# A change to a kernel

A Trainium2 kernel in raw Bass. Each change is traced through the code before it is run; then its result is given, and at the end why.

## The inputs

From the reference program:

~~~python
kernel_name = 'mk_vit_tower_d1_tok_img2048_r4_a6f3b7'
~~~

The reference program's inputs, by name, type and shape:

~~~text
x: float32 [16, 192, 64, 2]
L0_tok_log_dt: float32 [192]
L0_tok_B_ri: float32 [192, 64, 2]
L0_tok_inv_A_real: float32 [192, 64]
L0_tok_A_imag: float32 [192, 64]
L0_attn_weight_qkv: float32 [3072, 512]
L0_attn_weight_proj: float32 [512, 2048]
L0_ffn_router_weight: float32 [64, 512]
L0_ffn_router_bias: float32 [64]
L0_ffn_expert_bias: float32 [64, 512]
~~~

## The kernel

This version passes the check below. Parts that the changes do not touch are left out, as marked.

~~~python
from contextlib import ExitStack
import numpy as np
import concourse.bass as bass
from concourse import mybir
F32 = mybir.dt.float32
F16 = mybir.dt.float16
I32 = mybir.dt.int32
ALU = mybir.AluOpType
ACT = mybir.ActivationFunctionType
AX_X = mybir.AxisListType.X
RMAX = bass.bass_isa.ReduceOp.max
P = 128
BATCH, SEQ, MODES = 16, 192, 64
HID = 512
NKV, QPG, D = 4, 4, 128
NH = NKV * QPG
GROUP = QPG + 2
KT = HID // P
PAIRS = BATCH // 2
PT = 2 * SEQ
TT = PT // P
S0, S1 = P, SEQ - P
EXPERTS, TOP_K = 64, 8
EPS = 1e-5
NK_, NA, NJ = 16, HID // P, 8
NKA = NK_ + NA
NTAB = NKA + NJ
TAB_H = 32
CH = 8
CPG, NCH = TAB_H // CH, SEQ // CH
STORE_H = 16
BANK_H = 4
HHALF = SEQ // 2
X_SCALE = 2.0 ** 10
W_SCALE = 2.0 ** 14
QKV_STORE = 2.0 ** 9
P_SCALE = 2.0 ** 14
QKV_EVAC = QKV_STORE / (X_SCALE * W_SCALE)
OUT_EVAC = 1.0 / P_SCALE
NORM_FLOOR = 2.0 ** -60
MASKED = -1e30
ROUND = 1.5 * 2.0 ** 23
TWO_PI = 6.283185
# ... lines 44 to 47 left out
C_L = C_M1 + SEQ
C_OFF = C_L + NTAB
C_HALF = C_OFF + NTAB
C_ONE = C_HALF + 3
NCONST = C_ONE + 1
# ... lines 53 to 65 left out
RING = 5
def padded(g, prev, nxt):
    return prev and nxt and g < NKV - 1
# ... lines 69 to 89 left out
def body_tasks(prev, nxt):
    return [t for g in range(NKV) for t in slot_tasks(g, prev, nxt)]
TASKS = {
# ... lines 93 to 98 left out
SEGMENTS = list(TASKS)
ON_SCALAR = ("A", "V", "T", "D", "XX")
INDEX = {seg: {t: i for i, t in enumerate(ts)} for seg, ts in TASKS.items()}
SCALAR_INDEX = {seg: {t: i for i, t in enumerate([t for t in ts if t[0] in ON_SCALAR])} for seg, ts in TASKS.items()}
class Where:
    def __init__(self, seg, p):
        self.seg, self.p = seg, p
        self.prev = seg in ("mid", "last")
        self.next = seg in ("first", "mid")
class Signal:
    def __init__(self, sem, lead=0, first=0, mid=0, last=0, tail=0):
        self.sem = sem
        self.n = dict(lead=lead, first=first, mid=mid, last=last, tail=tail)
    def at(self, w, k):
        n, i = self.n, SEGMENTS.index(w.seg)
        before = sum(n[s] * (PAIRS - 2 if s == "mid" else 1) for s in SEGMENTS[:i])
        if w.seg != "mid":
            return before + k
        return w.p * n["mid"] + (before - n["mid"] + k)
def count(f):
    return {seg: f(seg) for seg in SEGMENTS}
def await_(eng, signal, w, k):
    v = signal.at(w, k)
    if not (isinstance(v, int) and v <= 0):
        eng.wait_ge(signal.sem, v)
def await_apart(eng, signal, w, k, spare):
    await_(eng, signal, w, k)
    if not isinstance(w.p, int):
        eng.sem_inc(spare, 1)
def vit_tower(nc, x, log_dt, b_ri, inv_a_real, a_imag, w_qkv, w_proj, r_weight, r_bias, e_bias, const, out):
    with ExitStack() as ctx:
        def sb(name, shape, dt=F32, c=ctx):
            return c.enter_context(nc.sbuf_tensor(name, shape, dt))
        def sem(name):
            return ctx.enter_context(nc.semaphore(name))
        h_dram = nc.dram_tensor("h_tokens", (BATCH * SEQ, HID), F32, kind="Internal").ap()
        out_rows = out.rearrange("c s l -> (c s) l")
        bank = [ctx.enter_context(nc.psum_tensor(f"bank{i}", [P, 512], F32)) for i in range(8)]
# ... lines 137 to 148 left out
        alpha, beta = wsc[:, 8:9], wsc[:, 10:11]
        one = ExitStack()
        G = sb("G", [P, 2, BATCH, SEQ], c=one)
        ht = sb("ht", [P, 2, STORE_H, P], c=one)
        x_a = ht[0:HHALF, :, :, :].rearrange("p i h b -> p (i h b)").rearrange("p (c s d m) -> p c s d m", c=BATCH // 2, s=2, d=2)
        phase_t = sb("phase_t", [P, TAB_H, NTAB], c=one)
        decay_t = sb("decay_t", [P, TAB_H, NTAB], c=one)
        sin_t = sb("sin_t", [P, 2, TAB_H, NTAB], c=one)
        cos_t = sb("cos_t", [P, 2, TAB_H, NTAB], c=one)
        pf_i = sb("pf_i", [P, 2, TAB_H, NA], c=one)
        pg = sb("pg", [P, 4, TAB_H, NA], c=one)
        ur = sb("ur", [P, SEQ], c=one)
        re = sb("re", [P, SEQ], c=one)
        fr = sb("fr", [P, SEQ], c=one)
        fi = sb("fi", [P, SEQ], c=one)
        junk = sb("junk", [P, 1024], F16, c=one)
        r_in = sb("r_in", [EXPERTS, HID], c=one)
        par = ExitStack()
        x_b = sb("x_b", [HHALF, BATCH // 2, 2, 2, 2 * MODES], c=par)
        par_in = sb("par_in", [HHALF, 2, 2, 2, MODES], c=par)
        b_in = sb("b_in", [HHALF, 2, 2, 2 * MODES], c=par)
        el = sb("el", [P, 2, SEQ], c=par)
        ev = sb("ev", [P, 4, 2, SEQ], c=par)
        pw = sb("pw", [P, 15, SEQ], c=par)
        bw = sb("bw", [P, 8, SEQ], c=par)
        par.close()
        QA = sb("QA", [P, 2, CH, NJ, NK_], c=one)
        QB = sb("QB", [P, 2, CH, NJ, NK_], c=one)
        CP = sb("CP", [P, 2, CH, NA, BATCH], c=one)
        CB = sb("CB", [P, 2, CH, NA, BATCH], c=one)
        one.close()
        results, weights = bank[0:3], bank[3:5]
        cos_j = bank[5][:, :].rearrange("p (i h j) -> p i h j", i=2, h=TAB_H)
        pf_r = bank[6][:, 0:2 * TAB_H * NA].rearrange("p (i h a) -> p i h a", i=2, h=TAB_H)
        CA = bank[7][:, :].rearrange("p (h a c) -> p h a c", h=CH, a=NA)
        H = sb("H", [P, TT, HID])
# ... lines 185 to 192 left out
        V = sb("V", [P, 2, TT, NKV * D], F16)
# ... lines 194 to 217 left out
        exps_made, norm_in, a_inverse, b_over_a, exp_less_one = (
            sem(s) for s in ("exps_made", "norm_in", "a_inverse", "b_over_a", "exp_less_one"))
        b_made = sem("b_made")
        decay_arg, decay, phase = sem("decay_arg"), sem("decay"), sem("phase")
        sines, cosines, sin_made, cos_made = (sem(s) for s in ("sines", "cosines", "sin_made", "cos_made"))
        cb_made, qb_made, cp_made = sem("cb_made"), sem("qb_made"), sem("cp_made")
# ... lines 224 to 253 left out
        LEAD, FIRST, LAST, TAIL = Where("lead", 0), Where("first", 0), Where("last", PAIRS - 1), Where("tail", PAIRS)
        def banks_of(w, g, b2, r2):
            return 1 + (b2 == 1 and r2 == 1 and padded(g, w.prev, w.next))
        def bodies(eng, lead, body, tail):
            lead(LEAD)
            body(FIRST)
            with eng.Fori(1, PAIRS - 1) as p:
                body(Where("mid", p))
            body(LAST)
            tail(TAIL)
        NG = NCH // CPG
        GT = 2 + BATCH
        W_TASKS = [("q", j) for j in range(NKV * GROUP)] + [("p", j, e) for j in range(KT) for e in range(0, NH, 4)]
        SQ_EACH, ROOTS = 3, 7
        NORM_MAX = ROOTS + 1
        W_FROM, W_EACH = ROOTS + 2, 3
        ARGS, SINES, SQUARED, POWERS = 0, 1, 2, 3
        BEHIND = 1
        def w_tasks(c):
            n = len(W_TASKS)
            return range(min(n, max(0, c - W_FROM) * W_EACH), min(n, max(0, c + 1 - W_FROM) * W_EACH))
        def head_pieces(part, j):
            if j < QPG:
                first = qT[:, part, :, j * S0:(j + 1) * S0]
                rest = qT[:, part, :, QPG * S0 + j * S1:QPG * S0 + (j + 1) * S1]
            else:
                first, rest = kT[:, part, :, 0:S0], kT[:, part, :, S0:SEQ]
            return [(first, lambda b: b[:, 0:2 * S0].rearrange("p (b s) -> p b s", b=2)),
                    (rest, lambda b: b[:, 2 * S0:PT].rearrange("p (b s) -> p b s", b=2))]
        def token_pieces(part, j):
            def piece(at, start, n):
                return (xT[:, part, :, at:at + n], lambda b: b[:, :].rearrange("p (k s) -> p k s", k=KT)[:, :, start:start + n])
            if j == 0:
                return [piece(0, 0, P)]
            if j == 1:
                return [piece(2 * S0, 0, S1), piece(S0, S1, P - S1)]
            return [piece(S0 + P - S1, 0, S1), piece(2 * S0 + S1, S1, S1)]
        def probs_out(part, i):
            if i < 2:
                return PT0[:, part, i, :, 0:S0]
            if i == 2:
                return PT0[:, part].rearrange("p b h s -> p (b h) s")[:, :, S0:SEQ]
            return PT1[:, part, :, :]
        def probs_in(b, i):
            if i < 2:
                return b[:, :].rearrange("p (h s) -> p h s", h=QPG)
            if i == 2:
                return b[:, :].rearrange("p (h s) -> p h s", h=2 * QPG)
            return b[:, 0:2 * P].rearrange("p (h s) -> p h s", h=QPG)
        def in_table(c):
            return c // CPG % 2, slice(CH * (c % CPG), CH * (c % CPG + 1))
        def j_of(t):
            return t.unsqueeze(3).broadcast_to([P, CH, NJ, NK_])
        def k_of(t):
            return t.unsqueeze(2).broadcast_to([P, CH, NJ, NK_])
        def g_of(r, c):
            return G[:, r, :, CH * c:CH * (c + 1)].rearrange("p c h -> p h c").unsqueeze(2).broadcast_to([P, CH, NA, BATCH])
        def a_of(t):
            return t.unsqueeze(3).broadcast_to([P, CH, NA, BATCH])
        def by_channel(v, g, n):
            return v[:, TAB_H * g:TAB_H * (g + 1)].unsqueeze(2).broadcast_to([P, TAB_H, n])
        def by_column(c0):
            return cst[:, c0:c0 + NTAB].unsqueeze(1).broadcast_to([P, TAB_H, NTAB])
        @block.sync
# ... lines 318 to 341 left out
            def load_h(w, q):
                sp.dma_start(H[:, :, :], h_dram[bass.ds(q * PT, PT), :].rearrange("(t p) l -> p t l", p=P)).then_inc(h_in.sem, 16)
            def lead(w):
                for i in range(2):
                    sp.wait_ge(ht_stored[i], 16 * NA * (SEQ // STORE_H // 2))
                load_h(w, 0)
            def body(w):
                if w.next:
                    await_(sp, xn_ready, w, 0)
                    load_h(w, w.p + 1)
                if w.prev:
                    await_(sp, acc_free, w, TT)
                sp.dma_start(Hr[:, :, :], h_dram[bass.ds(w.p * PT, PT), :].rearrange("(t p) l -> p t l", p=P)).then_inc(hr_in.sem, 16)
                if w.prev:
                    store_out(w, w.p - 1)
            def store_out(w, q):
                await_(sp, out_ready, w, 1)
                sp.dma_start(out_rows[bass.ds(q * PT, PT), :].rearrange("(t p) l -> p t l", p=P),
                             z[:, :, :]).then_inc(out_stored.sem, 16)
            def tail(w):
                store_out(w, PAIRS - 1)
                await_(sp, out_stored, w, 16)
            bodies(sp, lead, body, tail)
        @block.tensor
        def _(pe):
            pe.wait_ge(const_in, 16)
            na, nb = [0], [0]
            def bank_a():
                if na[0] >= len(results):
                    pe.wait_ge(a_free, na[0] - len(results) + 1)
                na[0] += 1
                return results[(na[0] - 1) % len(results)]
            def bank_b():
                if nb[0] >= len(weights):
                    pe.wait_ge(b_free, nb[0] - len(weights) + 1)
                nb[0] += 1
                return weights[(nb[0] - 1) % len(weights)]
# ... lines 379 to 431 left out
            def take(w, task):
                i = INDEX[w.seg][task]
                await_(pe, free, w, i + 1 - RING)
                return ring_bank[(ring_start(w) + i) % RING]
            def ready(w, task):
                await_(pe, free, w, INDEX[w.seg][task] + 1)
            def split_product(b, pairs_, rhs_of, lhs_of, last=True):
                n = len(pairs_)
                for i, t in enumerate(pairs_):
                    for c, (l, r) in enumerate(((0, 0), (0, 1), (1, 0))):
                        mm = pe.matmul(b, lhs_of(t, l), rhs_of(t, r), start=(i == 0 and c == 0),
                                       stop=(last and i == n - 1 and c == 2))
                return mm
            def xx(w):
                for j in range(TT):
                    await_(pe, xn_ready, w, j + 1)
                    b = take(w, ("XX", j))
                    for k in range(KT):
                        mm = pe.transpose(b[:, k * P:(k + 1) * P], xn[:, j, k * P:(k + 1) * P], ident)
                    mm.then_inc(full.sem, 1)
            def project(w, u, x_task):
                if x_task is not None:
                    ready(*x_task)
                for j in range(QPG + 1):
                    b = take(w, ("A", u, j))
                    row = GROUP * (u % NKV) + j
                    split_product(b[:, 0:PT], range(KT), lambda t, r: xT[:, r, t, :],
                                  lambda t, l: wq[:, row, l, t, :]).then_inc(full.sem, 1)
            def values(w):
                for t in range(TT):
                    b = take(w, ("V", t))
                    split_product(b[:, :], range(KT), lambda k, r: wq[:, QPG + 1::GROUP, r, k, :],
                                  lambda k, l: xT[:, l, k, t * P:(t + 1) * P]).then_inc(full.sem, 1)
# ... lines 465 to 495 left out
            def turn_z(w):
                for j in range(TT):
                    await_(pe, z_ready, w, j + 1)
                    b = take(w, ("Z", j))
                    for k in range(KT):
                        mm = pe.transpose(b[:, k * P:(k + 1) * P], z[:, j, k * P:(k + 1) * P], ident)
                    mm.then_inc(full.sem, 1)
            def logits(w):
                ready(w, ("Z", TT - 1))
                b = take(w, ("LG",))
                for j in range(TT):
                    for k in range(KT):
                        mm = pe.matmul(b[:, j * EXPERTS:(j + 1) * EXPERTS], zT[:, j, k, :], rwT[:, k, :],
                                       start=(k == 0), stop=(k == KT - 1))
                mm.then_inc(full.sem, 1)
            def turn_weights(w):
                b = take(w, ("WT",))
                await_apart(pe, w_ready, w, 1, pe_passed)
                for j in range(TT):
                    mm = pe.transpose(b[0:EXPERTS, j * P:(j + 1) * P], lg[:, 0, j, :], ident)
                mm.then_inc(full.sem, 1)
            def experts(w):
                ready(w, ("WT",))
                for j in range(TT):
                    b = take(w, ("EB", j))
                    pe.matmul(b[:, :], wT[:, j, :], eb[:, :], start=True, stop=True).then_inc(full.sem, 1)
            def lead(w):
                xx(w)
                project(w, 0, (w, ("XX", TT - 1)))
            def body(w):
                for g in range(NKV):
                    if g == 0:
                        if w.seg == "first":
                            await_(pe, free, LEAD, INDEX["lead"][("A", 0, QPG)] + 1)
                        elif w.seg == "mid":
                            await_(pe, free, w, INDEX["mid"][("A", NKV, QPG)] + 1 - len(TASKS["mid"]))
                        else:
                            await_(pe, free, w, INDEX["mid"][("A", NKV, QPG)] + 1 - len(TASKS["mid"]))
                    else:
                        ready(w, ("A", g, QPG))
# ... lines 536 to 540 left out
                    if g == 0 and w.prev:
                        await_(pe, free, w, INDEX["mid"][("D", NKV - 1, 1, 1)] + 1 - len(TASKS["mid"]))
                    if g > 0 or w.prev:
                        output_group(w, (g - 1) % NKV, (0, 1) if g > 0 else (0,))
# ... lines 545 to 572 left out
            def output_group(w, g, tiles):
                if g < NKV - 1:
                    ready(w, ("D", g, 1, 1))
                for j in tiles:
                    if g == 0 and w.prev:
                        await_(pe, acc_free, w, j + 1)
                    for h in range(QPG):
                        for c, (l, r) in enumerate(((0, 0), (0, 1), (1, 0))):
                            mm = pe.matmul(acc[j][:, :], oT[:, l, h, j * P:(j + 1) * P], wp[:, :, g * QPG + h, r, :],
                                           start=(g == 0 and h == 0 and c == 0), stop=(g == NKV - 1 and h == QPG - 1 and c == 2))
                    if g == NKV - 1:
                        mm.then_inc(acc_full.sem, 1)
            def tail(w):
                await_(pe, free, LAST, INDEX["last"][("D", NKV - 1, 1, 1)] + 1)
                output_group(w, NKV - 1, range(TT))
                turn_z(w)
                logits(w)
                turn_weights(w)
                experts(w)
            bodies(pe, lead, body, tail)
        @block.scalar
        def _(act):
            na = [0]
            def bank_a():
                na[0] += 1
                act.wait_ge(a_full, na[0])
                return results[(na[0] - 1) % len(results)]
            def cp(out_, in_):
                return act.activation(out_, in_, ACT.Copy)
            b = bank_a()
            cp(pw[:, 0, :], b[:, 0:SEQ])
            cp(el[:, 1, :], b[:, SEQ:2 * SEQ]).then_inc(a_free, 1)
            b = bank_a()
            cp(pw[:, 1:3, :], b[:, 0:2 * SEQ].rearrange("p (k h) -> p k h", k=2)).then_inc(a_free, 1)
            def moduli(g):
                act.wait_ge(decay_arg, g + 1)
                act.activation(decay_t[:, :, :], decay_t[:, :, :], ACT.Exp).then_inc(decay, 1)
            def sine_values(g):
                i = g % 2
                if g >= 2:
                    act.wait_ge(qb_made, CPG * (g - 1))
                    act.wait_ge(cp_made, CPG * (g - 1))
                act.wait_ge(phase, g + 1)
                act.activation(cos_t[:, i], phase_t[:, :, :], ACT.Sin, scale=TWO_PI / 2).then_inc(act1, 1)
                act.activation(sin_t[:, i, :, 0:NKA], phase_t[:, :, 0:NKA], ACT.Sin, scale=TWO_PI)
                act.activation(sin_t[:, i, :, NKA:], phase_t[:, :, NKA:], ACT.Sin, scale=-TWO_PI).then_inc(sines, 1)
            def cosine_values(g):
                i = g % 2
                act.wait_ge(act1, 2 * g + 1)
                act.activation(cos_t[:, i], cos_t[:, i], ACT.Square).then_inc(act1, 1)
                act.wait_ge(act1, 2 * g + 2)
                act.activation(cos_t[:, i], cos_t[:, i], ACT.Identity, scale=-2.0, bias=cst[:, C_ONE:C_ONE + 1]).then_inc(cosines, 1)
            for c in range(0, BATCH, 2):
                for r in range(2):
# ... lines 627 to 629 left out
            act.wait_ge(trig_in, 1)
            act.activation(pw[:, 6, :], re[:, :], ACT.Tanh, scale=0.5).then_inc(trig, 1)
            act.activation(pw[:, 7, :], pw[:, 5, :], ACT.Sin, scale=TWO_PI).then_inc(trig, 1)
            act.activation(pw[:, 8, :], pw[:, 5, :], ACT.Sin, scale=TWO_PI / 2).then_inc(trig, 1)
            moduli(0)
            sine_values(0)
# ... lines 636 to 638 left out
            n_sq = [0]
            def square(n):
                for i in range(n_sq[0], min(20, n_sq[0] + n)):
                    if i == 0:
                        act.wait_ge(wq_loaded, 16)
                    if i == 12:
                        act.wait_ge(wp_loaded, 16)
                    src = wq_flat[:, i * 1024:(i + 1) * 1024] if i < 12 else wp_flat[:, (i - 12) * 1024:(i - 11) * 1024]
                    if i:
                        act.wait_ge(squares, i)
                    act.activation(junk[:, :], src, ACT.Square, scale=2.0 ** -7, accum_out=sq[:, i:i + 1]).then_inc(squares, 1)
                n_sq[0] += n
            def table_part(c):
                g = c // CPG + 1
                if g < NG:
                    if c % CPG == ARGS:
                        moduli(g)
                    if c % CPG == SINES:
                        sine_values(g)
                    if c % CPG == SQUARED:
                        cosine_values(g)
            for c in range(BEHIND):
                table_part(c)
            for c in range(NCH):
                table_part(c + BEHIND)
                if c < ROOTS:
                    square(SQ_EACH)
                if c == ROOTS:
                    act.wait_ge(norms, 1)
                    act.activation(wsc[:, 2:4], wsc[:, 0:2], ACT.Sqrt, scale=2.0 ** 14).then_inc(roots, 1)
                store, h0 = divmod(CH * c, STORE_H)
                if h0 == 0 and store >= 2:
                    act.wait_ge(ht_stored[store % 2], 16 * NA * (store // 2))
                for h in range(h0, h0 + CH, BANK_H):
# ... lines 673 to 675 left out
                    for t in w_tasks(c)[:1] if h == h0 else w_tasks(c)[1:]:
# ... lines 677 to 682 left out
                        else:
                            hi = wp[:, W_TASKS[t][1], W_TASKS[t][2]:W_TASKS[t][2] + 4, 0, :]
                        act.activation(hi, src, ACT.Copy, scale=s_q if W_TASKS[t][0] == "q" else s_p).then_inc(b_hi, 1)
            act.preload_act_table(ACT.Exp)
            def copy_part(w, task, pieces, scale=1.0):
                i = INDEX[w.seg][task]
                await_(act, full, w, i + 1)
                b = ring_bank[(ring_start(w) + i) % RING]
                for out_, in_of in pieces:
                    ins = act.activation(out_, in_of(b), ACT.Copy, scale=scale)
                ins.then_inc(part_hi.sem, 1)
            def project(w, u):
                for j in range(QPG + 1):
                    copy_part(w, ("A", u, j), head_pieces(0, j), QKV_EVAC)
            def xx(w):
                for j in range(TT):
                    copy_part(w, ("XX", j), token_pieces(0, j), X_SCALE)
            def lead(w):
                xx(w)
                project(w, 0)
            def router_exp(w):
                await_(act, lg_in, w, 1)
                act.activation(lg[:, 1], lg[:, 0], ACT.Exp).then_inc(lg_exp.sem, 1)
            def body(w):
                for g in range(NKV):
# ... lines 708 to 731 left out
        def _(pool):
            npool = [0]
            def own(ins):
                npool[0] += 1
                ins.then_inc(pool1, 1)
                pool.wait_ge(pool1, npool[0])
            def decay_args(g):
                if g:
                    pool.wait_ge(sin_made, g)
                    pool.wait_ge(cos_made, g)
                pool.tensor_tensor(decay_t[:, :, :], by_channel(re, g, NTAB), by_column(C_L), ALU.mult).then_inc(decay_arg, 1)
            def table(g):
                i = g % 2
                pool.wait_ge(decay, g + 1)
                pool.wait_ge(sines, g + 1)
                own(pool.tensor_tensor(sin_t[:, i], sin_t[:, i], decay_t[:, :, :], ALU.mult))
                pool.tensor_tensor(pg[:, 2], sin_t[:, i, :, NK_:NKA], by_channel(fr, g, NA), ALU.mult).then_inc(sin_made, 1)
                pool.wait_ge(cos_made, g + 1)
                own(pool.tensor_tensor(pg[:, 3], cos_t[:, i, :, NK_:NKA], by_channel(fi, g, NA), ALU.mult))
                pool.wait_ge(sin_made, g + 1)
                own(pool.tensor_tensor(pf_i[:, i], pg[:, 2], pg[:, 3], ALU.add))
            pool.wait_ge(const_in, 16)
            pool.wait_ge(exps_made, 1)
            pool.wait_ge(a_free, 2)
            a_im, b_re, b_im = (pw[:, i, :] for i in range(3))
            a_re = ev[:, 2, 1, :]
            pool.tensor_tensor(bw[:, 4, :], a_re, a_re, ALU.mult)
            own(pool.tensor_tensor(bw[:, 5, :], a_im, a_im, ALU.mult))
            pool.tensor_tensor(bw[:, 0, :], bw[:, 4, :], bw[:, 5, :], ALU.add).then_inc(norm_in, 1)
            pool.tensor_tensor(bw[:, 2, :], b_im, a_im, ALU.mult)
            own(pool.tensor_tensor(bw[:, 3, :], b_re, a_re, ALU.mult))
            own(pool.tensor_tensor(bw[:, 6, :], bw[:, 2, :], bw[:, 3, :], ALU.subtract))
            pool.tensor_tensor(bw[:, 4, :], b_re, a_im, ALU.mult)
            own(pool.tensor_tensor(bw[:, 5, :], b_im, a_re, ALU.mult))
            own(pool.tensor_tensor(bw[:, 7, :], bw[:, 4, :], bw[:, 5, :], ALU.add))
            pool.wait_ge(trig_in, 1)
            decay_args(0)
            pool.wait_ge(a_inverse, 1)
            pool.tensor_tensor(bw[:, 2, :], bw[:, 6, :], bw[:, 1, :], ALU.mult)
            own(pool.tensor_tensor(bw[:, 3, :], bw[:, 7, :], bw[:, 1, :], ALU.mult))
            pool.sem_inc(b_over_a, 1)
            pool.wait_ge(exp_less_one, 1)
            pool.tensor_tensor(bw[:, 4, :], pw[:, 14, :], bw[:, 2, :], ALU.mult)
            own(pool.tensor_tensor(bw[:, 5, :], pw[:, 13, :], bw[:, 3, :], ALU.mult))
            pool.tensor_tensor(fi[:, :], bw[:, 4, :], bw[:, 5, :], ALU.subtract).then_inc(b_made, 1)
            pool.wait_ge(b_made, 2)
            table(0)
            for c in range(NCH):
                g = c // CPG
                if c % CPG == ARGS and g + 1 < NG:
                    decay_args(g + 1)
                if c % CPG == POWERS and g + 1 < NG:
                    table(g + 1)
                if c == NORM_MAX:
                    pool.wait_ge(roots, 1)
                    pool.partition_all_reduce(wsc[:, 4:6], wsc[:, 2:4], P, RMAX).then_inc(norm_max, 1)
                i, hs = in_table(c)
                if c == 0:
                    pool.wait_ge(a_free, GT)
                if c >= 2:
                    pool.wait_ge(cp_made, c - 1)
                    pool.wait_ge(a_full, GT + CH // BANK_H * (c - 1))
                pool.tensor_tensor(CB[:, c % 2], g_of(1, c), a_of(pf_i[:, i, hs]), ALU.mult).then_inc(cb_made, 1)
                pool.tensor_tensor(QB[:, c % 2], j_of(sin_t[:, i, hs, NKA:]), k_of(sin_t[:, i, hs, 0:NK_]), ALU.mult).then_inc(qb_made, 1)
            def normalise(w, g):
                for b2 in range(2):
                    await_(pool, recips, w, 2 * g + b2 + 1)
                    pool.tensor_tensor(P0[:, b2], P0[:, b2], rec[:, b2, 0:QPG].unsqueeze(2).broadcast_to([P, QPG, S0]), ALU.mult)
                    r1 = rec[:, b2, QPG:6].unsqueeze(2)
                    pool.tensor_tensor(P1[:, :, b2, 0:S0], P1[:, :, b2, 0:S0], r1.broadcast_to([P, 2, S0]), ALU.mult)
                    pool.tensor_tensor(P2[:, :, b2], P1[:, :, b2, S0:SEQ], r1.broadcast_to([P, 2, S1]), ALU.mult).then_inc(probs.sem, 1)
            def root(w, which, var, done):
                await_(pool, var, w, 1)
                pool.tensor_tensor(rstd[:, which, 1], rstd[:, which, 0], cst[:, C_HALF:C_HALF + TT], ALU.pow).then_inc(done.sem, 1)
            def body(w):
                for g in range(NKV):
                    normalise(w, g)
                    if g == 1 and w.prev:
                        root(w, 1, f_var, f_rstd)
                    if g == 1 and w.next:
                        root(w, 0, x_var, x_rstd)
            bodies(pool, lambda w: root(w, 0, x_var, x_rstd), body, lambda w: root(w, 1, f_var, f_rstd))
        @block.vector
        def _(dve):
            nd = [0]
            def own(ins):
                nd[0] += 1
                ins.then_inc(dve1, 1)
                dve.wait_ge(dve1, nd[0])
            def tt(o, a, b, op):
                own(dve.tensor_tensor(o, a, b, op))
            def ts(o, a, s1, s2, op0, op1):
                own(dve.tensor_scalar(o, a, s1, s2, op0, op1))
            def stt(o, a, s, b, op0, op1):
                own(dve.scalar_tensor_tensor(out=o, in0=a, scalar=s, in1=b, op0=op0, op1=op1))
            def low_weights(t):
                dve.wait_ge(b_hi, t + 1)
                task = W_TASKS[t]
                src = weights[t % len(weights)][:, :].rearrange("p (k d) -> p k d", k=4)
                if task[0] == "q":
                    hi, lo = wq[:, task[1], 0, :, :], wq[:, task[1], 1, :, :]
                else:
                    hi, lo = (wp[:, task[1], task[2]:task[2] + 4, i, :] for i in range(2))
                dve.scalar_tensor_tensor(out=lo, in0=src, scalar=s_q if task[0] == "q" else s_p, in1=hi,
                                         op0=ALU.mult, op1=ALU.subtract).then_inc(b_free, 1)
            dve.wait_ge(par_loaded, 16 * 7)
            dve.wait_ge(a_free, 2)
# ... lines 839 to 848 left out
            own(dve.tensor_scalar(e3.bitcast(I32), e0.bitcast(I32), 23, None, ALU.logical_shift_left, ALU.bypass))
            dve.scalar_tensor_tensor(out=e2, in0=e2, scalar=1.0, in1=e3, op0=ALU.add, op1=ALU.mult).then_inc(exps_made, 1)
            dve.wait_ge(exps_made, 1)
            dt, a = ev[:, 2, 0, :], ev[:, 2, 1, :]
# ... lines 853 to 859 left out
            ts(r(5), r(3), 0.5, None, ALU.mult, ALU.bypass)
            ts(r(4), r(5), ROUND, -ROUND, ALU.add, ALU.add)
            own(dve.tensor_tensor(r(5), r(5), r(4), ALU.subtract))
            dve.tensor_copy(r(4), r(5)).then_inc(trig_in, 1)
            def phases(g):
                if g:
                    dve.wait_ge(cosines, g)
                if g >= 2:
                    dve.wait_ge(cp_made, CPG * (g - 1))
                    dve.wait_ge(qb_made, CPG * (g - 1))
                tt(phase_t[:, :, :], by_channel(ur, g, NTAB), by_column(C_L), ALU.mult)
                tt(phase_t[:, :, :], phase_t[:, :, :], by_column(C_OFF), ALU.add)
                ts(cos_t[:, g % 2], phase_t[:, :, :], ROUND, -ROUND, ALU.add, ALU.add)
                dve.tensor_tensor(phase_t[:, :, :], phase_t[:, :, :], cos_t[:, g % 2], ALU.subtract).then_inc(phase, 1)
            def table(g):
                i = g % 2
                dve.wait_ge(decay, g + 1)
                dve.wait_ge(cosines, g + 1)
                own(dve.tensor_tensor(cos_t[:, i, :, 0:NKA], cos_t[:, i, :, 0:NKA], decay_t[:, :, 0:NKA], ALU.mult))
                dve.tensor_tensor(cos_j[:, i], cos_t[:, i, :, NKA:], decay_t[:, :, NKA:], ALU.mult).then_inc(cos_made, 1)
                tt(pg[:, 0], cos_t[:, i, :, NK_:NKA], by_channel(fr, g, NA), ALU.mult)
                dve.wait_ge(sin_made, g + 1)
                tt(pg[:, 1], sin_t[:, i, :, NK_:NKA], by_channel(fi, g, NA), ALU.mult)
                tt(pf_r[:, i], pg[:, 0], pg[:, 1], ALU.subtract)
            phases(0)
            dve.wait_ge(norm_in, 1)
            ts(bw[:, 0, :], bw[:, 0, :], 0.5, None, ALU.mult, ALU.bypass)
            dve.reciprocal(bw[:, 1, :], bw[:, 0, :]).then_inc(a_inverse, 1)
            dve.wait_ge(trig, 3)
            t_, sy, qy = r(6), r(7), r(8)
            ts(r(9), t_, -1.0, 1.0, ALU.mult, ALU.add)
            own(dve.reciprocal(r(10), r(9)))
            stt(r(9), t_, 2.0, r(10), ALU.mult, ALU.mult)
            tt(r(10), qy, qy, ALU.mult)
# ... lines 894 to 896 left out
            ts(r(13), r(12), -1.0, 1.0, ALU.mult, ALU.add)
            stt(r(14), r(9), 1.0, r(11), ALU.add, ALU.mult)
            tt(r(13), r(13), r(9), ALU.mult)
            dve.tensor_tensor(r(13), r(13), r(12), ALU.subtract).then_inc(exp_less_one, 1)
            dve.wait_ge(exp_less_one, 1)
            dve.wait_ge(b_over_a, 1)
            tt(r(10), r(13), bw[:, 2, :], ALU.mult)
            tt(r(11), r(14), bw[:, 3, :], ALU.mult)
            dve.tensor_tensor(fr[:, :], r(10), r(11), ALU.add).then_inc(b_made, 1)
            dve.wait_ge(b_made, 2)
            table(0)
            for c in range(NCH):
                g = c // CPG
                i, hs = in_table(c)
                for t in w_tasks(c - 2)[2:] if c >= 2 else ():
                    low_weights(t)
                if c % CPG == ARGS and g + 1 < NG:
                    phases(g + 1)
                if c % CPG == POWERS and g + 1 < NG:
                    table(g + 1)
                if c == ROOTS:
                    dve.wait_ge(squares, 20)
                    own(dve.tensor_reduce(wsc[:, 0:1], sq[:, 0:12], AX_X, ALU.add))
                    own(dve.tensor_reduce(wsc[:, 1:2], sq[:, 12:20], AX_X, ALU.add))
                    dve.tensor_scalar(wsc[:, 0:2], wsc[:, 0:2], NORM_FLOOR, None, ALU.max, ALU.bypass).then_inc(norms, 1)
                if c == W_FROM:
                    dve.wait_ge(norm_max, 1)
# ... lines 924 to 935 left out
                if c:
                    dve.wait_ge(cp_made, c)
                own(dve.tensor_tensor(CA, g_of(0, c), a_of(pf_r[:, i, hs]), ALU.mult))
                dve.tensor_tensor(QA[:, c % 2], j_of(cos_j[:, i, hs]), k_of(cos_t[:, i, hs, 0:NK_]), ALU.mult)
                for t in w_tasks(c - 1)[:1] if c else ():
                    low_weights(t)
                dve.wait_ge(cb_made, c + 1)
                dve.tensor_tensor(CP[:, c % 2], CA, CB[:, c % 2], ALU.subtract).then_inc(cp_made, 1)
                for t in w_tasks(c - 1)[1:2] if c else ():
                    low_weights(t)
# ... lines 946 to 948 left out
            dve.wait_ge(b_full, t + 1)
            dve.tensor_copy(rwT[:, :, :], weights[t % len(weights)][:, 0:KT * EXPERTS].rearrange("p (k e) -> p k e", k=KT)).then_inc(b_free, 1)
            steps = [0]
            def step(w, ins, apart=False):
                steps[0] += 1
                ins.then_inc(vec.sem, 1)
                if apart:
                    await_apart(dve, vec, w, steps[0], dve_passed)
                else:
                    await_(dve, vec, w, steps[0])
            def of(w, task):
                i = INDEX[w.seg][task]
                return ring_bank[(ring_start(w) + i) % RING]
            def low_part(w, task, pieces, hi_pieces, scale, banks=1):
                await_(dve, part_hi, w, SCALAR_INDEX[w.seg][task] + 1)
                for (lo, in_of), (hi, _) in zip(pieces, hi_pieces):
                    ins = dve.scalar_tensor_tensor(out=lo, in0=in_of(of(w, task)), scalar=scale, in1=hi,
                                                   op0=ALU.mult, op1=ALU.subtract)
                ins.then_inc(free.sem, banks)
            def h_stats(w):
                await_apart(dve, h_in, w, 16, dve_passed)
                for j in range(TT):
                    ins = dve.bn_stats(stat[:, 0, j, 0:6], H[:, j, :])
                step(w, ins, apart=True)
                normal(w, 0, x_var, vec, steps[0])
            def normal(w, which, var, signal, k):
                await_apart(dve, signal, w, k, dve_passed)
                for j in range(TT):
                    ins = dve.bn_aggr(mv[:, which, j, :], stat[:, which, j, 0:6])
                step(w, ins)
                dve.tensor_scalar(rstd[:, which, 0], mv[:, which, :, 1], EPS, None, ALU.add, ALU.bypass).then_inc(var.sem, 1)
            def x_norm(w):
                await_(dve, x_rstd, w, 1)
                for j in range(TT):
                    dve.tensor_scalar(xn[:, j, :], H[:, j, :], mv[:, 0, j, 0:1], rstd[:, 0, 1, j:j + 1],
                                      ALU.subtract, ALU.mult).then_inc(xn_ready.sem, 1)
            def xx(w):
                for j in range(TT):
                    low_part(w, ("XX", j), token_pieces(1, j), token_pieces(0, j), X_SCALE)
            def project(w, u, j):
                low_part(w, ("A", u, j), head_pieces(1, j), head_pieces(0, j), QKV_EVAC)
            def mask_max(w, g, b2):
# ... lines 991 to 1000 left out
                await_(dve, free, w, INDEX[w.seg][("S", g, b2, 1)] + 1)
                dve.tensor_scalar(nmx[:, b2, :], mx[:, b2, :], wsc[:, 9:10], None, ALU.mult, ALU.bypass).then_inc(neg_max.sem, 1)
            def reciprocals(w, g, b2):
                await_(dve, exps, w, 2 * g + b2 + 1)
                dve.reciprocal(rec[:, b2, :], sums[:, b2, :]).then_inc(recips.sem, 1)
            def residual(w):
                await_(dve, hr_in, w, 0)
                await_(dve, out_ready, w, 0)
                for j in range(TT):
                    await_(dve, acc_full, w, j + 1)
                    dve.scalar_tensor_tensor(out=h2[:, j, :], in0=acc[j][:, :], scalar=beta, in1=Hr[:, j, :],
                                             op0=ALU.mult, op1=ALU.add).then_inc(acc_free.sem, 1)
                for j in range(TT):
                    await_(dve, acc_free, w, j + 1)
                    ins = dve.bn_stats(stat[:, 1, j, 0:6], h2[:, j, :])
                step(w, ins, apart=True)
                normal(w, 1, f_var, vec, steps[0])
            def z_norm(w):
                await_(dve, f_rstd, w, 1)
                await_(dve, out_stored, w, 0)
                for j in range(TT):
                    dve.tensor_scalar(z[:, j, :], h2[:, j, :], mv[:, 1, j, 0:1], rstd[:, 1, 1, j:j + 1],
                                      ALU.subtract, ALU.mult).then_inc(z_ready.sem, 1)
            def z_turned(w):
                for j in range(TT):
                    await_(dve, full, w, INDEX[w.seg][("Z", j)] + 1)
                    dve.tensor_copy(zT[:, j], of(w, ("Z", j))[:, :].rearrange("p (k s) -> p k s", k=KT)).then_inc(free.sem, 1)
            def router_in(w):
                await_(dve, full, w, INDEX[w.seg][("LG",)] + 1)
                dve.tensor_tensor(lg[:, 0], of(w, ("LG",))[:, 0:TT * EXPERTS].rearrange("p (t e) -> p t e", t=TT),
                                  rb[:, :].unsqueeze(1).broadcast_to([P, TT, EXPERTS]), ALU.add).then_inc(free.sem, 1)
                await_(dve, free, w, INDEX[w.seg][("LG",)] + 1)
                step(w, dve.tensor_reduce(small[:, 0, :], lg[:, 0], AX_X, ALU.max))
                dve.tensor_tensor(lg[:, 0], lg[:, 0], small[:, 0, :].unsqueeze(2).broadcast_to([P, TT, EXPERTS]),
                                  ALU.subtract).then_inc(lg_in.sem, 1)
            def router_out(w):
                await_(dve, lg_exp, w, 1)
# ... lines 1038 to 1054 left out
            def weights_turned(w):
                await_(dve, full, w, INDEX[w.seg][("WT",)] + 1)
                dve.tensor_copy(wT[:, :, :], of(w, ("WT",))[0:EXPERTS, 0:TT * P].rearrange("p (t s) -> p t s", t=TT)).then_inc(free.sem, 1)
            def finish(w):
                for j in range(TT):
                    await_(dve, full, w, INDEX[w.seg][("EB", j)] + 1)
                    dve.tensor_tensor(z[:, j, :], of(w, ("EB", j))[:, :], h2[:, j, :], ALU.add).then_inc(free.sem, 1)
                await_(dve, free, w, INDEX[w.seg][("EB", TT - 1)] + 1)
                dve.tensor_copy(small[:, 0, :], small[:, 1, :]).then_inc(out_ready.sem, 1)
            def lead(w):
                steps[0] = 0
                h_stats(w)
                x_norm(w)
                xx(w)
                for j in range(QPG + 1):
                    project(w, 0, j)
                assert steps[0] == vec.n["lead"]
# ... lines 1072 to 1116 left out
            def tail(w):
                steps[0] = 0
                residual(w)
                z_norm(w)
                z_turned(w)
                router_in(w)
                router_out(w)
                weights_turned(w)
                finish(w)
            bodies(dve, lead, body, tail)
def ring_start(w):
    at, n = 0, {}
    for seg in SEGMENTS:
        n[seg] = at
        at = (at + len(TASKS[seg])) % RING
    assert len(TASKS["mid"]) % RING == 0
    return n[w.seg]
_INS = ["x", "L0_tok_log_dt", "L0_tok_B_ri", "L0_tok_inv_A_real", "L0_tok_A_imag", "L0_attn_weight_qkv",
        "L0_attn_weight_proj", "L0_ffn_router_weight", "L0_ffn_router_bias", "L0_ffn_expert_bias"]
def kernel(**inputs):
# ... lines 1137 to 1140 left out
    for name in _INS:
        a = np.ascontiguousarray(inputs[name])
        arrays[f"in_{name}"] = a
        args.append(nc.dram_tensor(f"in_{name}", a.shape, mybir.dt.from_np(a.dtype), kind="ExternalInput").ap())
    arrays["shape_constants"] = shape_constants()
    args.append(nc.dram_tensor("shape_constants", (P, NCONST), F32, kind="ExternalInput").ap())
    out = nc.dram_tensor("out", (BATCH, SEQ, HID), F32, kind="ExternalOutput").ap()
# ... lines 1148 to 1151 left out
~~~

## The check

Each version is built for the chip and then run in the instruction-level simulator with its race detector on. The run must end, and the outputs must be finite and agree with the reference within bounds. A version can fail by a data race, a semaphore race, a deadlock, NaN or inf, wrong values, a read of memory that it has not written, or a refusal by the build. The simulator fills memory that was never written with NaN and refuses most reads of bytes that still belong to an earlier tile. The race detector takes semaphore waits and drains, with what follows from them, as order. Queue order serves between TensorE's matmuls and transposes, except in the row-tile case below; on another engine it does not order a compute instruction's write after an earlier compute instruction's read, whatever the distance. It also counts as data races, when nothing orders them, two engines on one PSUM bank and 32-partition quadrant, reads included; two matmuls from different row tiles of one tiling mode into one bank and quadrant; and two Pool instructions in which different Q7 cores both read or both write the same 16 partitions, the cores being counted from each operand's start partition. A wait on an engine's compute instruction covers its earlier compute instructions. Most reads of SBUF or PSUM bytes last written under another tensor's name are refused, padding included.

## Change 1, to the kernel above

~~~diff
--- before.py
+++ after.py
@@ -152,7 +152,8 @@
         ht = sb("ht", [P, 2, STORE_H, P], c=one)
         x_a = ht[0:HHALF, :, :, :].rearrange("p i h b -> p (i h b)").rearrange("p (c s d m) -> p c s d m", c=BATCH // 2, s=2, d=2)
         phase_t = sb("phase_t", [P, TAB_H, NTAB], c=one)
-        decay_t = sb("decay_t", [P, TAB_H, NTAB], c=one)
+        whole = sb("whole", [P, TAB_H, NTAB], c=one)
+        decay_t = sb("decay_t", [P, 2, TAB_H, NTAB], c=one)
         sin_t = sb("sin_t", [P, 2, TAB_H, NTAB], c=one)
         cos_t = sb("cos_t", [P, 2, TAB_H, NTAB], c=one)
         pf_i = sb("pf_i", [P, 2, TAB_H, NA], c=one)
@@ -170,7 +171,8 @@
         el = sb("el", [P, 2, SEQ], c=par)
         ev = sb("ev", [P, 4, 2, SEQ], c=par)
         pw = sb("pw", [P, 15, SEQ], c=par)
-        bw = sb("bw", [P, 8, SEQ], c=par)
+        ab_rows = sb("ab_rows", [P, 2, SEQ], c=par)
+        bw = [ev[:, i, k, :] for i in (0, 1, 3) for k in range(2)] + [ab_rows[:, k, :] for k in range(2)]
         par.close()
         QA = sb("QA", [P, 2, CH, NJ, NK_], c=one)
         QB = sb("QB", [P, 2, CH, NJ, NK_], c=one)
@@ -264,14 +266,16 @@
         NG = NCH // CPG
         GT = 2 + BATCH
         W_TASKS = [("q", j) for j in range(NKV * GROUP)] + [("p", j, e) for j in range(KT) for e in range(0, NH, 4)]
-        SQ_EACH, ROOTS = 3, 7
+        SQ_FIRST, SQ_EACH, ROOTS = 4, 2, 8
         NORM_MAX = ROOTS + 1
-        W_FROM, W_EACH = ROOTS + 2, 3
-        ARGS, SINES, SQUARED, POWERS = 0, 1, 2, 3
-        BEHIND = 1
+        W_FROM, W_TO = ROOTS + 2, NCH
+        ARGS, PHASES, MODULI, SINES, SQUARED, POWERS = -1, 0, -1, 0, 1, 3
+        def table_at(c, part):
+            g, rest = divmod(c - part, CPG)
+            return g + 1 if rest == 0 and 0 < g + 1 < NG else None
         def w_tasks(c):
-            n = len(W_TASKS)
-            return range(min(n, max(0, c - W_FROM) * W_EACH), min(n, max(0, c + 1 - W_FROM) * W_EACH))
+            start, end = (len(W_TASKS) * min(max(i - W_FROM, 0), W_TO - W_FROM) // (W_TO - W_FROM) for i in (c, c + 1))
+            return range(start, end)
         def head_pieces(part, j):
             if j < QPG:
                 first = qT[:, part, :, j * S0:(j + 1) * S0]
@@ -606,7 +610,7 @@
             cp(pw[:, 1:3, :], b[:, 0:2 * SEQ].rearrange("p (k h) -> p k h", k=2)).then_inc(a_free, 1)
             def moduli(g):
                 act.wait_ge(decay_arg, g + 1)
-                act.activation(decay_t[:, :, :], decay_t[:, :, :], ACT.Exp).then_inc(decay, 1)
+                act.activation(decay_t[:, g % 2], decay_t[:, g % 2], ACT.Exp).then_inc(decay, 1)
             def sine_values(g):
                 i = g % 2
                 if g >= 2:
@@ -648,19 +652,14 @@
                         act.wait_ge(squares, i)
                     act.activation(junk[:, :], src, ACT.Square, scale=2.0 ** -7, accum_out=sq[:, i:i + 1]).then_inc(squares, 1)
                 n_sq[0] += n
-            def table_part(c):
-                g = c // CPG + 1
-                if g < NG:
-                    if c % CPG == ARGS:
-                        moduli(g)
-                    if c % CPG == SINES:
-                        sine_values(g)
-                    if c % CPG == SQUARED:
-                        cosine_values(g)
-            for c in range(BEHIND):
-                table_part(c)
+            def table_parts(c):
+                for part, make in ((MODULI, moduli), (SINES, sine_values), (SQUARED, cosine_values)):
+                    if table_at(c, part):
+                        make(table_at(c, part))
+            for c in range(-CPG, 0):
+                table_parts(c)
             for c in range(NCH):
-                table_part(c + BEHIND)
+                table_parts(c)
                 if c < ROOTS:
                     square(SQ_EACH)
                 if c == ROOTS:
@@ -736,15 +735,15 @@
                 ins.then_inc(pool1, 1)
                 pool.wait_ge(pool1, npool[0])
             def decay_args(g):
-                if g:
-                    pool.wait_ge(sin_made, g)
-                    pool.wait_ge(cos_made, g)
-                pool.tensor_tensor(decay_t[:, :, :], by_channel(re, g, NTAB), by_column(C_L), ALU.mult).then_inc(decay_arg, 1)
+                if g >= 2:
+                    pool.wait_ge(sin_made, g - 1)
+                    pool.wait_ge(cos_made, g - 1)
+                pool.tensor_tensor(decay_t[:, g % 2], by_channel(re, g, NTAB), by_column(C_L), ALU.mult).then_inc(decay_arg, 1)
             def table(g):
                 i = g % 2
                 pool.wait_ge(decay, g + 1)
                 pool.wait_ge(sines, g + 1)
-                own(pool.tensor_tensor(sin_t[:, i], sin_t[:, i], decay_t[:, :, :], ALU.mult))
+                own(pool.tensor_tensor(sin_t[:, i], sin_t[:, i], decay_t[:, i], ALU.mult))
                 pool.tensor_tensor(pg[:, 2], sin_t[:, i, :, NK_:NKA], by_channel(fr, g, NA), ALU.mult).then_inc(sin_made, 1)
                 pool.wait_ge(cos_made, g + 1)
                 own(pool.tensor_tensor(pg[:, 3], cos_t[:, i, :, NK_:NKA], by_channel(fi, g, NA), ALU.mult))
@@ -755,33 +754,36 @@
             pool.wait_ge(a_free, 2)
             a_im, b_re, b_im = (pw[:, i, :] for i in range(3))
             a_re = ev[:, 2, 1, :]
-            pool.tensor_tensor(bw[:, 4, :], a_re, a_re, ALU.mult)
-            own(pool.tensor_tensor(bw[:, 5, :], a_im, a_im, ALU.mult))
-            pool.tensor_tensor(bw[:, 0, :], bw[:, 4, :], bw[:, 5, :], ALU.add).then_inc(norm_in, 1)
-            pool.tensor_tensor(bw[:, 2, :], b_im, a_im, ALU.mult)
-            own(pool.tensor_tensor(bw[:, 3, :], b_re, a_re, ALU.mult))
-            own(pool.tensor_tensor(bw[:, 6, :], bw[:, 2, :], bw[:, 3, :], ALU.subtract))
-            pool.tensor_tensor(bw[:, 4, :], b_re, a_im, ALU.mult)
-            own(pool.tensor_tensor(bw[:, 5, :], b_im, a_re, ALU.mult))
-            own(pool.tensor_tensor(bw[:, 7, :], bw[:, 4, :], bw[:, 5, :], ALU.add))
+            pool.tensor_tensor(bw[4], a_re, a_re, ALU.mult)
+            own(pool.tensor_tensor(bw[5], a_im, a_im, ALU.mult))
+            pool.tensor_tensor(bw[0], bw[4], bw[5], ALU.add).then_inc(norm_in, 1)
+            pool.tensor_tensor(bw[2], b_im, a_im, ALU.mult)
+            own(pool.tensor_tensor(bw[3], b_re, a_re, ALU.mult))
+            own(pool.tensor_tensor(bw[6], bw[2], bw[3], ALU.subtract))
+            pool.tensor_tensor(bw[4], b_re, a_im, ALU.mult)
+            own(pool.tensor_tensor(bw[5], b_im, a_re, ALU.mult))
+            own(pool.tensor_tensor(bw[7], bw[4], bw[5], ALU.add))
             pool.wait_ge(trig_in, 1)
             decay_args(0)
             pool.wait_ge(a_inverse, 1)
-            pool.tensor_tensor(bw[:, 2, :], bw[:, 6, :], bw[:, 1, :], ALU.mult)
-            own(pool.tensor_tensor(bw[:, 3, :], bw[:, 7, :], bw[:, 1, :], ALU.mult))
+            pool.tensor_tensor(bw[2], bw[6], bw[1], ALU.mult)
+            own(pool.tensor_tensor(bw[3], bw[7], bw[1], ALU.mult))
             pool.sem_inc(b_over_a, 1)
             pool.wait_ge(exp_less_one, 1)
-            pool.tensor_tensor(bw[:, 4, :], pw[:, 14, :], bw[:, 2, :], ALU.mult)
-            own(pool.tensor_tensor(bw[:, 5, :], pw[:, 13, :], bw[:, 3, :], ALU.mult))
-            pool.tensor_tensor(fi[:, :], bw[:, 4, :], bw[:, 5, :], ALU.subtract).then_inc(b_made, 1)
+            pool.tensor_tensor(bw[4], pw[:, 14, :], bw[2], ALU.mult)
+            own(pool.tensor_tensor(bw[5], pw[:, 13, :], bw[3], ALU.mult))
+            pool.tensor_tensor(fi[:, :], bw[4], bw[5], ALU.subtract).then_inc(b_made, 1)
             pool.wait_ge(b_made, 2)
             table(0)
+            def table_parts(c):
+                for part, make in ((ARGS, decay_args), (POWERS, table)):
+                    if table_at(c, part):
+                        make(table_at(c, part))
+            for c in range(-CPG, 0):
+                table_parts(c)
             for c in range(NCH):
                 g = c // CPG
-                if c % CPG == ARGS and g + 1 < NG:
-                    decay_args(g + 1)
-                if c % CPG == POWERS and g + 1 < NG:
-                    table(g + 1)
+                table_parts(c)
                 if c == NORM_MAX:
                     pool.wait_ge(roots, 1)
                     pool.partition_all_reduce(wsc[:, 4:6], wsc[:, 2:4], P, RMAX).then_inc(norm_max, 1)
@@ -863,28 +865,25 @@
             dve.tensor_copy(r(4), r(5)).then_inc(trig_in, 1)
             def phases(g):
                 if g:
-                    dve.wait_ge(cosines, g)
-                if g >= 2:
-                    dve.wait_ge(cp_made, CPG * (g - 1))
-                    dve.wait_ge(qb_made, CPG * (g - 1))
+                    dve.wait_ge(sines, g)
                 tt(phase_t[:, :, :], by_channel(ur, g, NTAB), by_column(C_L), ALU.mult)
                 tt(phase_t[:, :, :], phase_t[:, :, :], by_column(C_OFF), ALU.add)
-                ts(cos_t[:, g % 2], phase_t[:, :, :], ROUND, -ROUND, ALU.add, ALU.add)
-                dve.tensor_tensor(phase_t[:, :, :], phase_t[:, :, :], cos_t[:, g % 2], ALU.subtract).then_inc(phase, 1)
+                ts(whole[:, :, :], phase_t[:, :, :], ROUND, -ROUND, ALU.add, ALU.add)
+                dve.tensor_tensor(phase_t[:, :, :], phase_t[:, :, :], whole[:, :, :], ALU.subtract).then_inc(phase, 1)
             def table(g):
                 i = g % 2
                 dve.wait_ge(decay, g + 1)
                 dve.wait_ge(cosines, g + 1)
-                own(dve.tensor_tensor(cos_t[:, i, :, 0:NKA], cos_t[:, i, :, 0:NKA], decay_t[:, :, 0:NKA], ALU.mult))
-                dve.tensor_tensor(cos_j[:, i], cos_t[:, i, :, NKA:], decay_t[:, :, NKA:], ALU.mult).then_inc(cos_made, 1)
+                own(dve.tensor_tensor(cos_t[:, i, :, 0:NKA], cos_t[:, i, :, 0:NKA], decay_t[:, i, :, 0:NKA], ALU.mult))
+                dve.tensor_tensor(cos_j[:, i], cos_t[:, i, :, NKA:], decay_t[:, i, :, NKA:], ALU.mult).then_inc(cos_made, 1)
                 tt(pg[:, 0], cos_t[:, i, :, NK_:NKA], by_channel(fr, g, NA), ALU.mult)
                 dve.wait_ge(sin_made, g + 1)
                 tt(pg[:, 1], sin_t[:, i, :, NK_:NKA], by_channel(fi, g, NA), ALU.mult)
                 tt(pf_r[:, i], pg[:, 0], pg[:, 1], ALU.subtract)
             phases(0)
             dve.wait_ge(norm_in, 1)
-            ts(bw[:, 0, :], bw[:, 0, :], 0.5, None, ALU.mult, ALU.bypass)
-            dve.reciprocal(bw[:, 1, :], bw[:, 0, :]).then_inc(a_inverse, 1)
+            ts(bw[0], bw[0], 0.5, None, ALU.mult, ALU.bypass)
+            dve.reciprocal(bw[1], bw[0]).then_inc(a_inverse, 1)
             dve.wait_ge(trig, 3)
             t_, sy, qy = r(6), r(7), r(8)
             ts(r(9), t_, -1.0, 1.0, ALU.mult, ALU.add)
@@ -900,20 +899,23 @@
             dve.tensor_tensor(r(13), r(13), r(12), ALU.subtract).then_inc(exp_less_one, 1)
             dve.wait_ge(exp_less_one, 1)
             dve.wait_ge(b_over_a, 1)
-            tt(r(10), r(13), bw[:, 2, :], ALU.mult)
-            tt(r(11), r(14), bw[:, 3, :], ALU.mult)
+            tt(r(10), r(13), bw[2], ALU.mult)
+            tt(r(11), r(14), bw[3], ALU.mult)
             dve.tensor_tensor(fr[:, :], r(10), r(11), ALU.add).then_inc(b_made, 1)
             dve.wait_ge(b_made, 2)
             table(0)
+            def table_parts(c):
+                for part, make in ((PHASES, phases), (POWERS, table)):
+                    if table_at(c, part):
+                        make(table_at(c, part))
+            for c in range(-CPG, 0):
+                table_parts(c)
             for c in range(NCH):
                 g = c // CPG
                 i, hs = in_table(c)
                 for t in w_tasks(c - 2)[2:] if c >= 2 else ():
                     low_weights(t)
-                if c % CPG == ARGS and g + 1 < NG:
-                    phases(g + 1)
-                if c % CPG == POWERS and g + 1 < NG:
-                    table(g + 1)
+                table_parts(c)
                 if c == ROOTS:
                     dve.wait_ge(squares, 20)
                     own(dve.tensor_reduce(wsc[:, 0:1], sq[:, 0:12], AX_X, ALU.add))
~~~

### Trace

1. Hunks in order.
 - `decay_t` gains a 2-slot axis; a new `whole` [P,32,28] is added.
 - `bw` stops being a tensor and becomes a list: six rows of `ev` (indices 0, 1, 3) and two of a new `ab_rows`.
 - Constants: `SQ_FIRST, SQ_EACH, ROOTS = 4, 2, 8` replace 3 and 7; `W_TO`, new part offsets and `table_at` appear; `w_tasks` spreads its tasks evenly.
 - ACT: `moduli` uses slot g%2; `table_parts` replaces `table_part` and the `BEHIND` loop.
 - Pool: `decay_args` waits are relaxed by one table; `table` reads slot i; `bw` indexing and `table_parts` change.
 - DVE: `phases` waits on `sines`, rounds into `whole` and drops the `cp_made`/`qb_made` waits; `table` reads slot i; `table_parts` is added.

2. Space. NTAB is 16+4+8 = 28, so `whole` adds 32*28*4 = 3584 B and the second `decay_t` slot another 3584 B. In `par`, `bw` gave up 6144 B and `ab_rows` takes 1536 B. At the deepest point of `par` the net is +2560 B per partition. The persistent tensors are partly in lines left out, so the total cannot be formed; the growth is small.

3. Do the new `bw` rows clash with `ev`? They alias e0, e1 and e3 if e_i is `ev[:, i]`; the definitions are left out. The last printed exponent step reads `e2` and `e3`, writes `e2` and carries `exps_made`. Pool begins with `pool.wait_ge(exps_made, 1)`, and a wait on an engine's compute instruction covers its earlier compute instructions. `a_re` is `ev[:, 2, 1, :]`, and index 2 is not in `(0, 1, 3)`. Rows 0, 1, 3 are therefore handed over, as far as the printed lines go. DVE's `bw[0]` is read after `norm_in`, and Pool's `bw[1]` after `a_inverse`.
 Is `bw[4]` rewritten while still read? The add into `bw[0]` reads bw[4] and bw[5]; the second write of bw[4] comes after two `own` calls, whose waits cover that add. The third write follows `own` on bw[7], which read it. Closed.

4. `table_at` by hand, CPG = 4, NCH = 24, NG = 6.
 - ARGS = -1: at c=-1, divmod(0,4) = (0,0), giving table 1; c=3 gives 2; c=15 gives 5; c=19 gives 6, refused by `< NG`.
 - PHASES = 0: c=-4 gives 0, refused by `0 < g + 1`; c=0 gives 1; c=16 gives 5.
 - MODULI matches ARGS, SINES is at 0, SQUARED at 1, POWERS at 3: c=3 gives table 1, before chunk 4 uses it.
 Each table 1 to 5 is made once by each engine.

5. `decay_t` slot reuse. `decay_args(2)` at c=3 writes slot 0 after `sin_made` >= 1 and `cos_made` >= 1. Pool's multiply by slot 0 is before the `sin_made` increment, and DVE's `cos_j` write, the last reader, carries `cos_made`. ACT's Exp was waited for through `decay`. At c=3 Pool runs ARGS for table 2 before POWERS for table 1, and the tables it waits on are table 0's, already issued. For table 5 at c=15 the waits are for 4, meaning tables 0 to 3, and table 3 was made at c=11. Closed by `pool.wait_ge(sin_made, g - 1)` and its partner.

6. `phase_t`, `whole` and `cos_t`. `phases(1)` overwrites `phase_t` after `sines` >= 1; the increment is on the last of three ACT readers, which covers the cosine one. `whole` is written with `own`, then read by the subtract carrying `phase`; ACT's sine waited on that, so the next `sines` wait also orders the reuse. DVE no longer writes `cos_t` in `phases`, and ACT's write in `sine_values(g)` for g >= 2 waits for `cp_made` and `qb_made` at 4(g-1). For g=2 at c=4 that is 4, reached by chunk 3. The `cp_made` increment at chunk c comes after DVE's reads of that chunk's `cos_t`. Closed.

7. Weight tasks. `W_TASKS` has 24 + 16 = 40 entries, W_FROM = 10 and W_TO = 24, so there are 14 steps. c=10 gives range(0,2), c=11 gives range(2,5), c=16 gives range(17,20), c=23 gives range(37,40). All 40 are covered once. The old split put only task 39 at c=23. The DVE lines finishing the remainder (946 to 948) are left out, so that end stays open.

8. Squares. The question is whether 20 are still made. The only printed call is `if c < ROOTS: square(SQ_EACH)`. Each call runs `range(n_sq[0], min(20, n_sq[0] + n))`.
 - Before: seven calls of 3, i.e. 0-2, 3-5, ..., 18-19, giving 20.
 - After: c=0 gives 0,1; c=1 gives 2,3; c=4 gives 8,9; c=7 gives 14,15. Then c=8 fails `c < ROOTS`. The total is 16.
 The missing 4 equal `SQ_FIRST`, a new name that no added line uses apart from its definition. A left-out unchanged line cannot use a name that did not exist before. The left-out lines just before `n_sq = [0]` also precede the definition of `square`. Another unseen call would have been needless in the old count, which already reached 20.

9. What 16 does. DVE at c == ROOTS = 8 executes `dve.wait_ge(squares, 20)`; the semaphore stops at 16. `norms` is incremented only after that wait, by the `tensor_scalar` with NORM_FLOOR. ACT at c=8 executes `act.wait_ge(norms, 1)` before its own chunk-8 work, so it stops too. Pool at c=9 waits on `roots`, which ACT increments after `norms`. With ACT no longer freeing result banks, PE stops as well. No engine can raise `squares` further, so the run cannot end.

10. Could anything fail earlier? Up to c=7 steps 3 to 6 found every new access ordered, the offsets legal, and all operands of `whole`, `decay_t` and `ab_rows` in SBUF, which Pool, ACT and DVE may address. `whole` is written before its first read. The open end in step 7 lies beyond c=8 and is never reached.

11. Ranking: the missing four squares stop DVE and ACT at chunk 8 on every schedule. The space figure and the unseen weight remainder are only possible faults. The forecast is a deadlock, with DVE waiting for `squares` 20 when only 16 are issued.

Verdict before the run: it deadlocks (chance of passing: 4 in 100).

### Result

The version deadlocked.

~~~text
DeadlockException: Deadlock detected!
simulate(): machine quiescent with 12 timeline(s) still parked — deadlock:
  The program has branches, so an instruction said to be still to come may never run.
  Core 0: DVE is stuck at I-5407 (TensorReduce, kernel.py:921): squares (Sem117) is 16 and must be >= 20. Everything found on this core that adds to it has run; ACT I-3935 (Activation, kernel.py:653) is the last in program order.
  Core 0: PL is stuck at I-4967 (PartitionAllReduce, kernel.py:789): roots (Sem119) is 0 and must be >= 1. ACT I-3947 (Activation, kernel.py:667) would add 1, but ACT is stuck at it.
  Core 0: ACT is stuck at I-3947 (Activation, kernel.py:667): norms (Sem118) is 0 and must be >= 1. DVE I-5411 (TensorScalarPtr, kernel.py:923) would add 1, but comes 2 instructions after I-5407, where DVE is stuck.
  Core 0: PE is stuck at I-436 (EventSemaphore, just before kernel.py:412): cp_made (Sem137) is 8 and must be >= 9. DVE I-5418 (TensorTensor, kernel.py:945) would add 1, but comes 6 instructions after I-5407, where DVE is stuck; 1
~~~

## Trying a fix

Steps 8 and 9 of the trace found this fault. The message has DVE at `squares` 16 of 20, ACT waiting for `norms` and Pool for `roots`. `SQ_FIRST`, set to 4, is never used; the repair has to issue those four squares before chunk 0.

~~~diff
--- before.py
+++ after.py
@@ -659,4 +659,5 @@
             for c in range(-CPG, 0):
                 table_parts(c)
+            square(SQ_FIRST)
             for c in range(NCH):
                 table_parts(c)
~~~

Four squares before the loop and two in each of chunks 0 to 7 make 20, so `squares` reaches 20 before ACT waits for `norms`. Index 12, with its `wp_loaded` wait, falls in chunk 4, as before change 1. No space is added. The main risk is what the deadlock hid: the new weight split leaves tasks 37 to 39 to chunk 23, and the lines likely to finish them on DVE are left out. Chance of passing: 89 in 100.

The patched version passed the check.

The run confirms that 20 Squares end the wait and that chunk 23's weight tasks finish; it was not run on a chip. The patch cures the fault and keeps the change. "before chunk 0" is not a must: any place ahead of ACT's `norms` wait would do. ACT's chunk-0 `sine_values(1)` now follows four Squares and their `wq_loaded` wait. The forecast guessed at left-out DVE lines, which there must also finish task 36.

## Why change 1 failed

The rule is the code's own: a semaphore wait needs the semaphore to reach its value, here 20 increments of 1. Before the change, 3 per call over 7 calls reached the cap of 20, so the same wait was met. The table offsets and the weight constants in that hunk do not affect this count. A chip would hang too; the Trainium skill's page on debugging hangs names an unsatisfiable set of semaphore waits as a usual cause.

The trace in hindsight. The forecast was right, and steps 8 and 9 decided it. Step 9's reason for PE is not the reported one: PE waits for an increment of `cp_made` that DVE's chunk 8 would add, and not for a result bank that ACT frees. Step 9 is also wrong that ACT's `norms` wait comes before its own chunk-8 work: `table_parts(8)` runs `sine_values(3)` first. That does not change the outcome.

Step 3 rested on left-out definitions of e0, e1 and e3; the patched version keeps those rows and passed. Step 8 rested on the left-out lines before `n_sq = [0]`; the message settles that, with I-3935 last to add. Step 7's unseen remainder lies after the stop, and the patched version, which keeps that split, settles it for the check. Step 7 is false about the old split: with W_FROM = 9 and W_EACH = 3, task 39 fell at c=22 and c=23 had no task; the forecast does not rest on it.

To carry over. When a change retunes how many increments a loop issues per trip, multiply trips by the new amount, add what is issued outside the loop, and compare with every constant wait on that semaphore; a new constant that no line uses can be a sign that its call is missing.
